# A change to a kernel

A Trainium2 kernel in raw Bass. Each change is traced through the code before it is run; then its result is given, and at the end why.

## The inputs

From the reference program:

~~~python
kernel_name = 'mk_flamingo_gated_d1_seqx_r4_dd8f09'
~~~

The reference program's inputs, by name, type and shape:

~~~text
x: float32 [8, 256, 256]
ctx_1024: float32 [8, 120, 256]
g_xattn: float32 [1]
g_ffn: float32 [1]
L0_xattn_Wq: float32 [256, 16, 16]
L0_xattn_Wk: float32 [256, 4, 16]
L0_xattn_Wv: float32 [256, 4, 16]
L0_xattn_Wo: float32 [16, 256]
L0_ffn_gate_w: float32 [8, 256]
L0_ffn_gate_up_proj: float32 [8, 2048, 256]
L0_ffn_down_proj: float32 [8, 256, 1024]
~~~

## The kernel

This version passes the check below. Parts that the changes do not touch are left out, as marked.

~~~python
from contextlib import ExitStack
import numpy as np
import concourse.bass as bass
from concourse import mybir
F32 = mybir.dt.float32
F32R = mybir.dt.float32r
BF16 = mybir.dt.bfloat16
I32 = mybir.dt.int32
U32 = mybir.dt.uint32
ALU = mybir.AluOpType
ACT = mybir.ActivationFunctionType
AX = mybir.AxisListType
P = 128
B, S, D = 8, 256, 256
A = 120
KVH, GROUPS, HD = 4, 4, 16
E, I = 8, 1024
T = B * S
NT = T // P
TB = S // P
KC = D // P
HR = 2 * HD
EPS = 1e-5
LEAD = 2
NBLK = (2 * T + LEAD * P + E * (P - 1)) // P
NCOL = NBLK + 5
FULL = 2 * T // P
PAIRS = (FULL - LEAD) // 2
HALF = I // 2
JH = HALF // P
GU = KC * 2 * I
DN = (I // P) * D
RING = 4
CODES = 8 * (E - 2) + 7
PIECE = GU // 2
PIECES_GU = GU // PIECE
CHUNK = 512
assert DN == PIECE
CAP = T + P
SLOTS = E * CAP // P
BEGINS = SLOTS + 2
META = E
XW = D + E + 2
RSTD, SHIFT = E, E + 1
KEEP = 16
SETS = ((0, 1), (2, 3), (4, 5), (6,), (7,))
KEYS = ((0, 1), (1, 4), (4, 8))
SET_OF = {b: g for g, s in enumerate(SETS) for b in s}
ENDS = {s[-1]: g for g, s in enumerate(SETS)}
NS = len(SETS)
LEAD_SET = 1
assert E * (P - 1) + LEAD * P < CAP and FULL % 2 == 0 and LEAD == 2
PAIR = KVH // 2
RANK_AT = KVH * A
QUAD = P // KVH
assert HD + E <= QUAD and A < P
INV_AT = D + E
PICKS = 2 * TB
DEPTH = 4
WOG_AT = 160
CONSTS = {}
# ... lines 62 to 70 left out
NCONST = _const_columns()
NKV = 2 * KC * P + KC * KVH * HD + KC * E + 2
NWQ = KC * GROUPS * P
def build_program(nc, x_d, xT_d, ctx_d, kvw_d, wq_d, wo_d, woT_d, gu_d, dn_d, const_d, out_d):
    rows_d = nc.dram_tensor("rows_scratch", (T + P, XW), F32, kind="Internal").ap()
    ctx = ExitStack()
    with ctx:
        def sb(name, shape, dt=F32):
            return ctx.enter_context(nc.sbuf_tensor(name, shape, dt))
        def sem(name):
            return ctx.enter_context(nc.semaphore(name))
# ... lines 82 to 91 left out
        ones = sb("ones", [P, P])
# ... lines 93 to 127 left out
        chosen = sb("chosen", [P, NT + 1, E], BF16)
        before_bf = sb("before_bf", [P, P], BF16)
        hole_bf = sb("hole_bf", [P, 1, E], BF16)
        hole = sb("hole", [P, 1])
        token_lead = sb("token_lead", [P, LEAD], I32)
        lead_expert = sb("lead_expert", [P, 1], I32)
        first_silu = sb("first_silu", [P, 1])
        ones_bf = sb("ones_bf", [P, P], BF16)
        base_bf = sb("base_bf", [P, 1, E], BF16)
        slot_i = sb("slot_i", [P, 2, NT, 2], I32)
        slot_f = sb("slot_f", [P, 2, NT, 2])
        slot, place = slot_f[:, 0, :, :], slot_f[:, 1, :, :]
        value = sb("value", [P, NT, 2])
# ... lines 141 to 176 left out
        late = xT_all[:, :, :].rearrange("p k n -> p (k n)")
# ... lines 178 to 195 left out
        misc = ctx.enter_context(nc.psum_tensor("misc", [P, 512], F32))
        qbank = ctx.enter_context(nc.psum_tensor("qbank", [P, 512], F32))
        sc = ctx.enter_context(nc.psum_tensor("sc", [P, TB, 512], F32))
        pT = ctx.enter_context(nc.psum_tensor("pT", [P, TB, 512], F32))
        att = ctx.enter_context(nc.psum_tensor("att", [P, TB, 512], F32))
        bank = [misc[:, :], qbank[:, :]] + [sc[:, i, :] for i in range(TB)] + [pT[:, i, :] for i in range(TB)] + [att[:, i, :] for i in range(TB)]
        o_ps, rden_ps = misc[:, 0:S], misc[:, S:2 * S]
        def score_ps(j, hh):
            at = (PAIR * j + hh % PAIR) * A
            return sc[:, hh // PAIR, at:at + A]
        inv_ps = att[:, 0, INV_AT:INV_AT + BEGINS]
        tab_ps = att[0:1, 1, D:D + 5 * NCOL]
        assert D + 5 * NCOL <= 512 - 3 * E
        count_ps = sc[:, 1, RANK_AT:RANK_AT + E]
        lead_inv_ps = qbank[:, 0:BEGINS]
        last_inv_ps = att[:, 1, 0:BEGINS]
        rank_ps = sc[:, 0, RANK_AT:RANK_AT + 4 * E].rearrange("p (t e) -> p t e", e=E)
        last_rank_ps = att[:, 1, 512 - 3 * E:512].rearrange("p (t e) -> p t e", e=E)
        def c(name, n=P):
            a, b = CONSTS[name]
            return const[0:n, a:b]
        ident = c("ident")
        const_in, masks_in, wkv_in, wq_in, wo_in, woT_in = (
            sem(n) for n in ("const_in", "masks_in", "wkv_in", "wq_in", "wo_in", "woT_in"))
# ... lines 220 to 234 left out
        chosen_ready, rank_psum, slot_ready, value_ready, gap_ready, odds_ready, row_ready = (
            sem(n) for n in ("chosen_ready", "rank_psum", "slot_ready", "value_ready", "gap_ready", "odds_ready",
                             "row_ready"))
        hits_ready, last_hits, upto_ready, inverted, token_at_ready, rows_out, rows_filler, out_init, zero_out = (
            sem(n) for n in ("hits_ready", "last_hits", "upto_ready", "inverted", "token_at_ready", "rows_out", "rows_filler",
                             "out_init", "zero_out"))
        rows_tabled, tab_psum, tables_ready, all_landed = (
            sem(n) for n in ("rows_tabled", "tab_psum", "tables_ready", "all_landed"))
# ... lines 243 to 246 left out
        w_hi, w_lo, w_lo_first = sem("w_hi"), sem("w_lo"), sem("w_lo_first")
        x_loaded = [sem(f"x_loaded{p}") for p in range(2)]
# ... lines 249 to 251 left out
        x_staged, xT_made, xT_hi, xT_split = (sem(n) for n in ("x_staged", "xT_made", "xT_hi", "xT_split"))
# ... lines 253 to 255 left out
        def x_bank(s):
            return bank[4 + s] if isinstance(s, int) and s < LEAD else bank[7]
        def gu_part(where, part, col, n):
            flat = gu[:, :, :, :].rearrange("p s q n -> p (s q n)")
            return flat[:, bass.ds(where * (2 * GU) + (part * GU + col), n)]
        def dn_part(where, part, col, n):
            flat = dn[:, :, :, :].rearrange("p s q n -> p (s q n)")
            return flat[:, bass.ds(where * (2 * DN) + (part * DN + col), n)]
        def piece_of(where, part, p):
            return gu_part(where, part, p * PIECE, PIECE) if p < 2 else dn_part(where, part, 0, DN)
        def chunk_of(part, p, n):
            if p < 2:
                return gu[:, 0, part, p * PIECE + n * CHUNK:p * PIECE + (n + 1) * CHUNK]
            return dn[:, 0, part, n * CHUNK:(n + 1) * CHUNK]
        def rank_bank(g):
            return last_rank_ps if g == NS - 1 else rank_ps
        def tiles_of(g):
            return TB * SETS[g][0], TB * (SETS[g][-1] + 1)
        x_v = x_d[0:T, :].rearrange("(t p) d -> p t d", p=P)
        SPAN = 2 * S
        EARLY_CONST = CONSTS["before"][0]
        def load_xT(eng, g):
            eng.dma_start(xT_all[:, :, SPAN * g:SPAN * (g + 1)], xT_d[:, :, SPAN * g:SPAN * (g + 1)])\
               .then_inc(xT_in[g], 16)
        def load_x(eng, b):
            eng.dma_start(x[:, TB * b:TB * b + TB, :], x_v[:, TB * b:TB * b + TB, :]).then_inc(x_in[b], 16)
        @block.sync
        def _(sp):
            sp.dma_start(kvw[:, :], kvw_d).then_inc(wkv_in, 16)
            sp.dma_start(heads[:, :], wq_d).then_inc(wq_in, 16)
            load_xT(sp, 0)
            load_x(sp, 0)
            load_x(sp, 1)
            load_xT(sp, 1)
            def load_piece(q):
                e, p = divmod(q, 3)
                if e >= 1:
                    sp.wait_ge(w_lo, q - 2)
                src = gu_d[e][:, p * PIECE:(p + 1) * PIECE] if p < 2 else dn_d[e]
                sp.dma_start(wraw[:, p * PIECE:(p + 1) * PIECE], src).then_inc(w_in[p], 16)
            load_x(sp, 2)
            load_x(sp, 3)
            sp.dma_start(const[:, EARLY_CONST:NCONST], const_d[:, EARLY_CONST:NCONST]).then_inc(masks_in, 16)
            load_piece(0)
            load_xT(sp, 2)
# ... lines 301 to 306 left out
            load_x(sp, 7)
            sp.dma_start(out_d[0:P, :], x_d[T:T + P, 0:D]).then_inc(zero_out, 16)
            sp.dma_start(rows_d[0:P, :], x_d[T:T + P, :]).then_inc(rows_filler, 16)
            out_v = out_d[P:P + T, :].rearrange("(t p) d -> p t d", p=P)
            rows_v = rows_d[P:P + T, :].rearrange("(t p) d -> p t d", p=P)
            def store_rows(g):
                a, z = TB * SETS[g][0], TB * (SETS[g][-1] + 1)
                sp.wait_ge(row_ready, g + 1)
                sp.wait_ge(rstd2_ready, z if g < NS - 2 else 2 * B)
                sp.dma_start(rows_v[:, a:z, :], x[:, a:z, :]).then_inc(lead_rows_out if g <= LEAD_SET else rows_out, 16)
            for b in range(B):
                if b - 2 in ENDS:
                    store_rows(ENDS[b - 2])
                sp.wait_ge(x2_ready, b + 1)
                sp.dma_start(out_v[:, TB * b:TB * b + TB, :], x[:, TB * b:TB * b + TB, 0:D]).then_inc(out_init, 16)
                if 3 <= b <= 4:
                    load_piece(b)
            store_rows(NS - 2)
            store_rows(NS - 1)
            for q in range(5, 3 * E):
                load_piece(q)
            sp.wait_ge(out_init, 16 * B)
            sp.wait_ge(zero_out, 16)
            sp.wait_ge(all_landed, 1)
            sp.wait_ge(loads_ended, 1)
        @block.gpsimd
        def _(pool):
            nc.gpsimd.memset(ones[:, :], 1.0).then_inc(fills, 1)
            nc.gpsimd.memset(ones_bf[:, :], 1.0).then_inc(fills, 1)
            nc.gpsimd.memset(expo[:, :], -0.5).then_inc(fills, 1)
# ... lines 337 to 344 left out
            def split_low(e, p):
                pool.wait_ge(w_hi, 3 * e + (p + 1))
                where = e & 1
                nc.gpsimd.tensor_tensor(piece_of(where, 1, p), wraw[:, p * PIECE:(p + 1) * PIECE],
                                        piece_of(where, 0, p), ALU.subtract).then_inc(w_lo, 1)
            def split_low_first(p, a=0, z=PIECE // CHUNK):
                pool.wait_ge(w_hi, p + 1)
                for n in range(a, z):
                    nc.gpsimd.tensor_tensor(chunk_of(1, p, n), wraw[:, p * PIECE + n * CHUNK:p * PIECE + (n + 1) * CHUNK],
                                            chunk_of(0, p, n), ALU.subtract).then_inc(w_lo_first, 1)
            n_step = [0]
            def power(var, b, n, out, sig):
# ... lines 357 to 361 left out
            def score_scale(b, n):
                pool.wait_ge(moments1, TB * (b + n))
                power(mv, b, n, rs[:, TB * b:TB * (b + n)], rs_ready)
            def second_norm(g):
                a, n = SETS[g][0], len(SETS[g])
                pool.wait_ge(moments2, TB * (a + n))
                rstd = x[:, TB * a:TB * (a + n), D + RSTD]
                power(mv2, a, n, rstd, rstd2_ready)
                pool.wait_ge(rstd2_ready, 2 * a + n)
                tmp = mean_rstd[:, g % 2, 0:TB * n]
                n_step[0] += 1
                nc.gpsimd.tensor_tensor(tmp, mv2[:, TB * a:TB * (a + n), 0], rstd, ALU.mult).then_inc(pool_step, 1)
                pool.wait_ge(pool_step, n_step[0])
                nc.gpsimd.tensor_scalar(x[:, TB * a:TB * (a + n), D + SHIFT], tmp, -1.0, None, ALU.mult)\
                  .then_inc(rstd2_ready, n)
            def last_rstds():
                a, n = SETS[NS - 2][0], 2
                pool.wait_ge(moments2, TB * (a + n))
                pool.wait_ge(rstd2_ready, 2 * a)
                power(mv2, a, n, x[:, TB * a:TB * (a + n), D + RSTD], rstd2_ready)
            def share_out(g):
                a, z = tiles_of(g)
                n = z - a
                pool.wait_ge(chosen_ready, g + 1)
                pool.wait_ge(odds_ready, g + 1)
                if g >= 1:
                    pool.wait_ge(row_ready, g)
                n_step[0] += 1
                nc.gpsimd.tensor_tensor(wpart[:, 0:n, :, :], pick[:, a:z, :, :],
                                        odds[:, a:z, :].rearrange("p t (k o) -> p t k o", o=1).broadcast_to([P, n, 2, E]),
                                        ALU.mult).then_inc(pool_step, 1)
                pool.wait_ge(pool_step, n_step[0])
                nc.gpsimd.tensor_tensor(x[:, a:z, D:D + E], wpart[:, 0:n, 0, :], wpart[:, 0:n, 1, :], ALU.add)\
                  .then_inc(row_ready, 1)
            def place_values(g):
                a, z = tiles_of(g)
                pool.wait_ge(slot_ready, g + 1)
                nc.gpsimd.tensor_tensor(
                    value[:, a:z, :], c("token")[:, a:z].rearrange("p (t o) -> p t o", o=1).broadcast_to([P, z - a, 2]),
                    place[:, a:z, :], ALU.subtract).then_inc(value_ready, 1)
                pool.wait_ge(value_ready, g + 1)
            def mark_places(b):
                if b >= DEPTH:
                    pool.wait_ge(inverted, b - DEPTH + 1)
                for i in range(PICKS):
                    t, k = TB * b + i // 2, i % 2
                    ins = nc.gpsimd.tensor_scalar(at_place[b % DEPTH][:, i, :], c("place"), place[:, t, k:k + 1],
                                                  value[:, t, k:k + 1], ALU.is_equal, ALU.mult)
                ins.then_inc(hits_ready, 1)
            def column(s):
                return pool.value_load(tab[0:1, 4, bass.ds(s, 1)], min_val=0, max_val=SLOTS - 1)
            def keep_index(into, s, i):
                nc.gpsimd.tensor_copy(into[:, i:i + 1], token_at[:, bass.ds(column(s), 1)]).then_inc(index_kept, 1)
            def gather(s, q, index, ready=T):
                if not isinstance(s, int) or s >= 2:
# ... lines 417 to 419 left out
                nc.gpsimd.indirect_dma_start(out=xg[:, q, :], out_offset=None, in_=rows_d[0:P + ready, :],
                                             in_offset=bass.IndirectOffsetOnAxis(ap=index, axis=0)).then_inc(x_loaded[q], 16)
            def gather_lead():
                pool.wait_ge(lead_ready, 1)
                pool.wait_ge(rows_filler, 16)
                pool.wait_ge(lead_rows_out, 16 * (LEAD_SET + 1))
                for s in range(LEAD):
                    gather(s, s % 2, token_lead[:, s:s + 1], ready=S * (SETS[LEAD_SET][-1] + 1))
            score_scale(0, 1)
            score_scale(1, 1)
            score_scale(2, 2)
            pool.wait_ge(masks_in, 16)
            split_low_first(0)
            for t in range(1, B + 1):
                if t in (2, 4):
                    score_scale(t + 2, 2)
                if t == B:
                    place_values(NS - 2)
                    last_rstds()
                    share_out(NS - 2)
                elif t == B - 1:
                    place_values(NS - 3)
                    for b in SETS[NS - 3]:
                        mark_places(b)
                    share_out(NS - 3)
                elif t - 2 in ENDS:
                    place_values(ENDS[t - 2])
                    for b in SETS[ENDS[t - 2]]:
                        mark_places(b)
                    share_out(ENDS[t - 2])
                    if ENDS[t - 2] == LEAD_SET:
                        split_low_first(2, 0, 2)
                        gather_lead()
                        split_low_first(2, 2, 4)
                        pool.wait_ge(w_lo_first, 3 * (PIECE // CHUNK))
                        pool.sem_inc(w_lo, 1)
                if t - 1 in ENDS and t < B - 1:
                    second_norm(ENDS[t - 1])
                if t == 1:
                    split_low_first(1)
                if t == 4:
                    pool.wait_ge(w_lo_first, 2 * (PIECE // CHUNK))
                    pool.sem_inc(w_lo, 2)
            share_out(NS - 1)
# ... lines 464 to 469 left out
            def middle_piece(s):
                v = pool.value_load(tab[0:1, 1, bass.ds(s, 1)], min_val=0, max_val=CODES)
                with pool.If(v > 0):
                    split_low((v >> 3) + 1, 1)
            def end_pieces(s):
                v = pool.value_load(tab[0:1, 2, bass.ds(s, 1)], min_val=0, max_val=CODES)
                with pool.If(v > 0):
                    for p in range(3):
                        with pool.If((v & (1 << p)) > 0):
                            split_low((v >> 3) + 1, p)
            def step(s, r, lead=False):
                if not lead:
                    middle_piece(s)
                pool.wait_ge(index_kept, s * 2 + 3)
                here, ahead = (r + 1) % RING, (r + 2) % RING
                scatter(s - 1, r, index_out[:, r:r + 1])
                gather(s + 4, here % 2, index_in[:, here:here + 1])
                keep_index(index_out, s, here)
                keep_index(index_in, s + 5, ahead)
                if lead:
                    split_low(1, 1)
                    split_low(1, 2)
                else:
                    end_pieces(s)
                pool.wait_ge(y_added, 16 * s)
                pool.sem_inc(y_free, 1)
# ... lines 496 to 498 left out
            pool.wait_ge(index_kept, 2)
            pool.wait_ge(rows_out, 16 * (NS - 1 - LEAD_SET))
            gather(LEAD, LEAD % 2, index_in[:, LEAD:LEAD + 1])
            pool.wait_ge(tables_ready, 1)
# ... lines 503 to 514 left out
            SURE = (FULL - 1) // RING
# ... lines 516 to 526 left out
            ROUNDS = (NBLK - 1) // RING
# ... lines 528 to 538 left out
        def _(act):
            def load_ctx(g):
                a, z = KEYS[g][0] * A, KEYS[g][1] * A
                act.dma_start(ctxT[:, :, a:z], ctx_d[:, :, a:z]).then_inc(ctx_in[g], 16)
# ... lines 543 to 550 left out
            def split_high(e, p):
                act.wait_ge(w_in[p], (e + 1) * 16)
                where = e & 1
                nc.scalar.activation(piece_of(where, 0, p), wraw[:, p * PIECE:(p + 1) * PIECE],
                                     ACT.Copy).then_inc(w_hi, 1)
# ... lines 556 to 572 left out
            def copy_shares(b):
                act.wait_ge(rden_psum, b + 1)
                if b >= 1:
                    act.wait_ge(oT_ready, b)
                nc.scalar.activation(rdenT[:, :], rden_ps, ACT.Copy).then_inc(rden_copied, 1)
            def copy_v(n, b0, b1, src):
                act.wait_ge(v_psum, n)
                act.wait_ge(fills, 4)
                nc.scalar.activation(v[:, b0:b1, :, 0:HD].rearrange("a b h d -> a (b h) d"),
                                     src.rearrange("a (n d) -> a n d", d=HD), ACT.Copy).then_inc(v_ready, 1)
# ... lines 583 to 590 left out
            def second_odds(g):
                act.wait_ge(gap_ready, g + 1)
                act.wait_ge(rstd2_ready, 2 * SETS[g][0] + len(SETS[g]) if g < NS - 2 else 2 * SETS[NS - 2][0] + 2)
                for t in range(TB * SETS[g][0], TB * (SETS[g][-1] + 1)):
                    ins = nc.scalar.activation(odds[:, t, :], gaps[:, t, :], ACT.Exp, scale=x[:, t, D + RSTD:D + RSTD + 1])
                ins.then_inc(odds_ready, 1)
            def stage(s, q):
                act.wait_ge(x_loaded[q], 16 * ((s >> 1) + 1))
                nc.scalar.activation(xs[:, :], xg[:, q, 0:D], ACT.Identity, scale=xg[:, q, D + RSTD:D + RSTD + 1],
                                     bias=xg[:, q, D + SHIFT:D + SHIFT + 1]).then_inc(x_staged, 1)
                nc.scalar.activation(meta[:, bass.ds((s & (KEEP - 1)) * META, META)], xg[:, q, D:D + META], ACT.Copy)\
                  .then_inc(weights_kept, 1)
            def x_high(s, par):
                act.wait_ge(xT_made, s + 1)
                nc.scalar.activation(xT[:, par, 0, :, :].rearrange("p c t -> p (c t)"), x_bank(s)[:, 0:D],
                                     ACT.Copy).then_inc(xT_hi, 1)
# ... lines 607 to 632 left out
            def gate(s, hf):
                act.wait_ge(gu_made, 2 * s + hf + 1)
                if not isinstance(s, int) or s >= 1:
                    act.wait_ge(h_made, 2 * s + hf - 1)
                nc.scalar.activation(silu[:, hf, :], bank[2 * hf][:, :], ACT.Silu).then_inc(silu_made, 1)
            def h_high(s, hf):
                act.wait_ge(hT_made, 2 * s + hf + 1)
                nc.scalar.activation(hT[:, hf, 0, :], bank[4 + hf][:, :], ACT.Copy).then_inc(hT_hi, 1)
            def middle_piece(s):
                v = act.value_load(tab[0:1, 1, bass.ds(s, 1)], min_val=0, max_val=CODES)
                with act.If(v > 0):
                    split_high((v >> 3) + 1, 1)
            def end_pieces(s):
                v = act.value_load(tab[0:1, 2, bass.ds(s, 1)], min_val=0, max_val=CODES)
                with act.If(v > 0):
                    if not isinstance(s, int) or s >= 1:
                        act.wait_ge(y_made, s)
                    for p in range(3):
                        with act.If((v & (1 << p)) > 0):
                            split_high((v >> 3) + 1, p)
            def step(s, par):
                gate(s, 0)
                h_high(s - 1, 1)
                x_high(s + 1, 1 - par)
                stage(s + 2, par)
                middle_piece(s)
                gate(s, 1)
                h_high(s, 0)
                end_pieces(s)
            nc.scalar.activation(first_silu[:, :], ones[:, 0:1], ACT.Silu)
            gate(0, 0)
            gate(0, 1)
            h_high(0, 0)
            second_odds(NS - 2)
            second_odds(NS - 1)
            gate(1, 0)
            h_high(0, 1)
            split_high(1, 0)
            gate(1, 1)
            stage(2, 0)
            x_high(2, 0)
            h_high(1, 0)
            split_high(1, 1)
            stage(3, 1)
            split_high(1, 2)
            act.wait_ge(tables_ready, 1)
            with act.Fori(0, PAIRS) as i:
                step(i * 2 + LEAD, 0)
# ... lines 681 to 691 left out
            h_high(last, 1)
            act.wait_ge(x_loaded[0], 16 * ((last + 6) >> 1))
            act.wait_ge(x_loaded[1], 16 * ((last + 5) >> 1))
            act.sem_inc(loads_ended, 1)
        @block.tensor
        def _(pe):
# ... lines 698 to 714 left out
            def warm_up(n):
                for _ in range(n):
                    nc.tensor.matmul(qbank[:, 0:P], ones[:, :], ones[:, :], start=True, stop=True)
# ... lines 718 to 771 left out
            def ranks(g):
                a, z = TB * SETS[g][0], TB * (SETS[g][-1] + 1)
                n = z - a
                wide = n + (z == NT)
                if g >= 1:
                    pe.wait_ge(slot_ready, g)
                if g == LEAD_SET + 1:
                    pe.wait_ge(hole_ready, 1)
                pe.wait_ge(exp_done, TB * min(SETS[g][-1] + 3, B))
                if g == NS - 1:
                    pe.wait_ge(x2_ready, B)
                out = rank_bank(g)[:, 0:wide, :].rearrange("p t e -> p (t e)")
                if g == LEAD_SET:
                    pe.wait_ge(chosen_ready, g + 1)
                    for t in range(z):
                        nc.tensor.matmul(count_ps, ones_bf[:, :], chosen[:, t, :], start=(t == 0), stop=(t == z - 1))
                nc.tensor.matmul(out, ones_bf[:, :], base_bf[:, :, :].broadcast_to([P, wide, E]), start=True, stop=False)
                if g > LEAD_SET:
                    nc.tensor.matmul(out, ones_bf[:, :], hole_bf[:, :, :].broadcast_to([P, wide, E]), start=False, stop=False)
                for t in range(a):
                    nc.tensor.matmul(out, ones_bf[:, :], chosen[:, t:t + 1, :].broadcast_to([P, wide, E]),
                                     start=False, stop=False)
                pe.wait_ge(chosen_ready, g + 1)
                for t in range(a, z):
                    later = a + wide - (t + 1)
                    if later:
                        nc.tensor.matmul(rank_bank(g)[:, t + 1 - a:wide, :].rearrange("p t e -> p (t e)"), ones_bf[:, :],
                                         chosen[:, t:t + 1, :].broadcast_to([P, later, E]), start=False, stop=False)
                nc.tensor.matmul(out, before_bf[:, :], chosen[:, a:a + wide, :].rearrange("p t e -> p (t e)"),
                                 start=False, stop=True).then_inc(rank_psum, 1)
            def invert(b, first, last, to):
                if b >= B - 2:
                    pe.wait_ge(last_hits, b - (B - 3))
                else:
                    pe.wait_ge(hits_ready, b + 1)
                pe.wait_ge(upto_ready, b + 1)
                for i in range(PICKS):
                    mm = nc.tensor.matmul(to, at_place[b % DEPTH][:, i, :], upto[:, b % DEPTH, i, :],
                                          start=(b == first and i == 0), stop=(b == last and i == PICKS - 1))
                mm.then_inc(inverted, 1)
# ... lines 812 to 835 left out
            def transpose_x(s):
                pe.wait_ge(x_staged, s + 1)
                if not isinstance(s, int) or s >= 1:
                    pe.wait_ge(xT_split, s)
                for k in range(KC):
                    mm = nc.tensor.transpose(x_bank(s)[:, k * P:(k + 1) * P], xs[:, k * P:(k + 1) * P], ident)
                mm.then_inc(xT_made, 1)
# ... lines 843 to 878 left out
            def expand(s, par, hf, e, between=None):
                if hf == 0:
                    pe.wait_ge(xT_hi, s + 1)
                    pe.wait_ge(w_lo, PIECES_GU if isinstance(s, int) and s < LEAD else (e + 1) * 3)
                if not isinstance(s, int) or s >= 1:
                    pe.wait_ge(h_made, 2 * s + hf - 1)
                where = e & 1
                for k in range(KC):
                    if k == 1 and between is not None:
                        between()
                    for xp, wp in ((0, 0), (0, 1), (1, 0)):
                        if hf == 0 and k == 0 and xp == 1:
                            pe.wait_ge(xT_split, s + 1)
                        for n, col in ((0, hf * HALF), (1, I + hf * HALF)):
                            mm = nc.tensor.matmul(bank[2 * hf + n][:, :], xT[:, par, xp, k, :],
                                                  gu_part(where, wp, k * 2 * I + col, HALF),
                                                  start=(k == 0 and xp == 0 and wp == 0), stop=(k == KC - 1 and xp == 1))
                mm.then_inc(gu_made, 1)
            def transpose_h(s, hf):
                pe.wait_ge(h_made, 2 * s + hf + 1)
                if not isinstance(s, int) or s >= 1:
                    pe.wait_ge(hT_split, 2 * s + hf - 1)
                for j in range(JH):
                    mm = nc.tensor.transpose(bank[4 + hf][:, j * P:(j + 1) * P], h[:, hf, j * P:(j + 1) * P], ident)
                mm.then_inc(hT_made, 1)
            def contract(s, hf, e):
                pe.wait_ge(hT_split, 2 * s + hf + 1)
                if isinstance(s, int) and s == 0 and hf == 0:
                    pe.wait_ge(w_lo, 3)
                if hf == 0 and (not isinstance(s, int) or s >= 1):
                    pe.wait_ge(y_out, s)
                where = e & 1
                for j in range(JH):
                    for hp, wp in ((0, 0), (0, 1), (1, 0)):
                        mm = nc.tensor.matmul(bank[6][:, 0:D], hT[:, hf, hp, j * P:(j + 1) * P],
                                              dn_part(where, wp, (hf * JH + j) * D, D),
                                              start=(hf == 0 and j == 0 and hp == 0 and wp == 0),
                                              stop=(hf == 1 and j == JH - 1 and hp == 1))
                if hf == 1:
                    mm.then_inc(y_made, 1)
            def expert_of(s):
                return pe.value_load(tab[0:1, 0, bass.ds(s, 1)], min_val=0, max_val=E - 1)
            def step(s, par):
                e = expert_of(s)
                expand(s, par, 0, e)
                e_before = expert_of(s - 1)
                transpose_h(s - 1, 1)
                contract(s - 1, 0, e_before)
                transpose_x(s + 1)
                expand(s, par, 1, e)
                transpose_h(s, 0)
                contract(s - 1, 1, e_before)
            def ranks_and_second_rows():
                ranks(NS - 2)
                transpose_x(1)
            def last_ranks():
                ranks(NS - 1)
            def turn_tables():
                pe.wait_ge(rows_tabled, 1)
                for k in range(5):
                    mm = nc.tensor.matmul(tab_ps[:, k * NCOL:(k + 1) * NCOL], tab_rows[:, k:k + 1], ident[:, 0:NCOL],
                                          start=True, stop=True)
                mm.then_inc(tab_psum, 1)
            late = SETS[NS - 3][0]
            pe.wait_ge(lead_expert_set, 1)
            e = pe.value_load(lead_expert[0:1, 0:1], min_val=0, max_val=E - 1)
            expand(0, 0, 0, e, between=ranks_and_second_rows)
            pe.wait_ge(slot_ready, NS - 1)
            expand(0, 0, 1, e, between=last_ranks)
            transpose_h(0, 0)
            expand(1, 1, 0, e)
            transpose_h(0, 1)
            pe.wait_ge(ends_read, 1)
            for b in SETS[NS - 3]:
                invert(b, late, B - 1, last_inv_ps)
            contract(0, 0, e)
            invert(B - 2, late, B - 1, last_inv_ps)
            invert(B - 1, late, B - 1, last_inv_ps)
            expand(1, 1, 1, e)
            transpose_h(1, 0)
            contract(0, 1, e)
            turn_tables()
            transpose_x(2)
            pe.wait_ge(tables_ready, 1)
# ... lines 963 to 980 left out
        def _(dve):
            V = nc.vector
            n_step = [0]
            def link(ins):
                n_step[0] += 1
                ins.then_inc(dve_step, 1)
                dve.wait_ge(dve_step, n_step[0])
            def moments(b, of, into, sig):
# ... lines 989 to 994 left out
            def first_moments(b):
                dve.wait_ge(x_in[b], 16)
                moments(b, stats, mv, moments1)
# ... lines 998 to 1026 left out
            def normalise_o(b):
                dve.wait_ge(o_psum, b + 1)
                if b >= 1:
                    dve.wait_ge(att_psum, b)
                V.tensor_tensor(oT[:, :], o_ps, rdenT[:, :], ALU.mult).then_inc(oT_ready, 1)
# ... lines 1032 to 1040 left out
            def best_two(b):
                dve.wait_ge(att_psum, b + 1)
                for j in range(TB):
                    V.max(top[:, TB * b + j, :], att[:, j, D:D + E]).then_inc(dve_step, 1)
                    n_step[0] += 1
                dve.wait_ge(dve_step, n_step[0])
                V.tensor_tensor(ties[:, TB * b:TB * (b + 1), :, :],
                                att[:, :, D:D + E].rearrange("p j (k e) -> p j k e", k=1).broadcast_to([P, TB, 2, E]),
                                top[:, TB * b:TB * (b + 1), 0:2].rearrange("p j (k e) -> p j k e", e=1)
                                .broadcast_to([P, TB, 2, E]), ALU.is_equal).then_inc(top_done, 1)
            def choose(g):
                a, z = tiles_of(g)
                dve.wait_ge(top_done, SETS[g][-1] + 1)
                n = z - a
                both = ties[:, a:z, :, :]
                link(V.tensor_tensor(both, both, c("prio").rearrange("p (o q e) -> p o q e", o=1, q=1)
                                     .broadcast_to([P, n, 2, E]), ALU.mult))
                def first_of(k):
                    link(V.tensor_reduce(best[:, 0:n, 0], ties[:, a:z, k, :], AX.X, ALU.max))
                    link(V.tensor_tensor(pick[:, a:z, k, :], ties[:, a:z, k, :], best[:, 0:n, :].broadcast_to([P, n, E]),
                                         ALU.is_equal))
                first_of(0)
                link(V.scalar_tensor_tensor(out=ties[:, a:z, 1, :], in0=pick[:, a:z, 0, :], scalar=-2.0 * E,
                                            in1=ties[:, a:z, 1, :], op0=ALU.mult, op1=ALU.add))
                first_of(1)
                V.tensor_tensor(chosen[:, a:z, :], pick[:, a:z, 0, :], pick[:, a:z, 1, :], ALU.add)\
                 .then_inc(chosen_ready, 1)
            def add_residual(b):
                rows = x[:, TB * b:TB * b + TB, 0:D]
                V.tensor_tensor(rows, att[:, :, 0:D], rows, ALU.add).then_inc(x2_ready, 1)
            def second_moments(b):
                dve.wait_ge(x2_ready, b + 1)
                moments(b, stats2, mv2, moments2)
            def logit_gap(g):
                a, z = tiles_of(g)
                V.tensor_tensor(gaps[:, a:z, :], top[:, a:z, 0:2], top[:, a:z, 0:1].broadcast_to([P, z - a, 2]),
                                ALU.subtract).then_inc(gap_ready, 1)
            def ranks_of_picks(g):
                a, z = tiles_of(g)
                n = z - a
                dve.wait_ge(rank_psum, g + 1)
                link(V.tensor_tensor(prod[:, 0:n, :, :], pick[:, a:z, :, :],
                                     rank_bank(g)[:, 0:n, :].rearrange("p t (o e) -> p t o e", o=1).broadcast_to([P, n, 2, E]),
                                     ALU.mult))
            def leave_hole():
                link(V.tensor_scalar(hole[0:1, :], count_ps[0:1, 0:1], -1.0, float(LEAD * P), ALU.mult, ALU.add))
                V.tensor_scalar(hole_bf[0:1, 0, 0:1], hole[0:1, :], 0.0, None, ALU.max).then_inc(hole_ready, 1)
            def slots(g):
                a, z = tiles_of(g)
                n = z - a
                whole = lambda ap, i: ap[:, i, a:z, :].rearrange("p t k -> p (t k)")
                with nc.allow_low_precision(reason="whole numbers below 2 ** 24"):
                    link(V.tensor_reduce(whole(slot_i, 0), prod[:, 0:n, :, :].rearrange("p t k e -> p (t k) e"),
                                         AX.X, ALU.add))
                link(V.tensor_scalar(whole(slot_i, 1), whole(slot_i, 0), P - 1, None, ALU.bitwise_and))
                V.tensor_copy(slot_f[:, :, a:z, :], slot_i[:, :, a:z, :]).then_inc(slot_ready, 1)
            def mark_slots(b):
                dve.wait_ge(slot_ready, SET_OF[b] + 1)
                if b >= DEPTH:
                    dve.wait_ge(inverted, b - DEPTH + 1)
                V.tensor_tensor(upto[:, b % DEPTH, :, :],
                                c("begin").rearrange("p (o n) -> p o n", o=1).broadcast_to([P, PICKS, BEGINS]),
                                slot[:, TB * b:TB * (b + 1), :].rearrange("p t (k o) -> p (t k) o", o=1)
                                .broadcast_to([P, PICKS, BEGINS]), ALU.is_le).then_inc(upto_ready, 1)
            def value_of_last():
                a, z = tiles_of(NS - 1)
                dve.wait_ge(slot_ready, NS)
                link(V.tensor_tensor(
                    value[:, a:z, :], c("token")[:, a:z].rearrange("p (t o) -> p t o", o=1).broadcast_to([P, z - a, 2]),
                    place[:, a:z, :], ALU.subtract))
            def mark_places(b):
                dve.wait_ge(inverted, b - DEPTH + 1)
                for i in range(PICKS):
                    t, k = TB * b + i // 2, i % 2
                    ins = V.tensor_scalar(at_place[b % DEPTH][:, i, :], c("place"), place[:, t, k:k + 1],
                                          value[:, t, k:k + 1], ALU.is_equal, ALU.mult)
                ins.then_inc(last_hits, 1)
            def last_shifts():
                a, n = SETS[NS - 2][0], 2
                rows = slice(TB * a, TB * (a + n))
                dve.wait_ge(rstd2_ready, 2 * a + n)
                V.scalar_tensor_tensor(out=x[:, rows, D + SHIFT], in0=mv2[:, rows, 0], scalar=-1.0,
                                       in1=x[:, rows, D + RSTD], op0=ALU.mult, op1=ALU.mult).then_inc(rstd2_ready, n)
            def add_places(g):
                dve.wait_ge(inverted, SETS[g][-1] + 1)
                if g == 0:
                    link(V.tensor_copy(from_begin, inv_ps))
                else:
                    inverse = lead_inv_ps if g == LEAD_SET else last_inv_ps
                    link(V.tensor_tensor(from_begin, inverse, from_begin, ALU.add))
            def find_tokens():
                add_places(NS - 1)
                V.scalar_tensor_tensor(out=token_at[:, :], in0=from_begin[:, 0:SLOTS], scalar=c("filler"),
                                       in1=from_begin[:, 1:SLOTS + 1], op0=ALU.add, op1=ALU.subtract).then_inc(token_at_ready, 1)
            def x_low(s, par):
                dve.wait_ge(xT_hi, s + 1)
                V.tensor_tensor(xT[:, par, 1, :, :].rearrange("p c t -> p (c t)"), x_bank(s)[:, 0:D],
                                xT[:, par, 0, :, :].rearrange("p c t -> p (c t)"), ALU.subtract).then_inc(xT_split, 1)
            def product(s, hf):
                dve.wait_ge(silu_made, 2 * s + hf + 1)
                if not isinstance(s, int) or s >= 1:
                    dve.wait_ge(hT_made, 2 * s + hf - 1)
                V.tensor_tensor(h[:, hf, :], silu[:, hf, :], bank[2 * hf + 1][:, :], ALU.mult).then_inc(h_made, 1)
            def h_low(s, hf):
                dve.wait_ge(hT_hi, 2 * s + hf + 1)
                V.tensor_tensor(hT[:, hf, 1, :], bank[4 + hf][:, :], hT[:, hf, 0, :], ALU.subtract)\
                 .then_inc(hT_split, 1)
            def weigh(s, last=False):
                e = dve.value_load(tab[0:1, 0, bass.ds(s, 1)], min_val=0, max_val=E - 1)
                dve.wait_ge(weights_kept, s + 1)
                kept = meta[:, bass.ds((s & (KEEP - 1)) * META, E)]
                V.tensor_reduce(den[:, :], kept, AX.X, ALU.add).then_inc(den_made, 1)
                dve.wait_ge(den_made, s * 2 + 1)
                V.reciprocal(den[:, :], den[:, :]).then_inc(den_made, 1)
                dve.wait_ge(den_made, s * 2 + 2)
                scale = weight[:, s & 1:(s & 1) + 1] if isinstance(s, int) else weight[:, bass.ds(s & 1, 1)]
                V.tensor_scalar(scale, meta[:, bass.ds((s & (KEEP - 1)) * META + e, 1)], den[:, 0:1], tg[:, 1:2],
                                ALU.mult, ALU.mult).then_inc(weight_made, 1)
                dve.wait_ge(weight_made, s + 1)
                dve.wait_ge(y_made, s + 1)
                if last:
                    dve.wait_ge(y_free, s + RING)
                else:
                    dve.wait_ge(y_free, s + 1)
                out = y[:, 0, :] if last else y[:, :, :].rearrange("p r d -> p (r d)")[:, bass.ds((s & (RING - 1)) * D, D)]
                V.tensor_scalar(out, bank[6][:, 0:D], scale, None, ALU.mult).then_inc(y_out, 1)
# ... lines 1167 to 1227 left out
                    link(V.tensor_copy(before_bf[:, :], c("before")))
# ... lines 1229 to 1255 left out
                        if t + 3 < B:
                            first_moments(t + 3)
            x_low(0, 0)
            best_two(B - 1)
            logit_gap(NS - 1)
            add_residual(B - 1)
            ranks_of_picks(NS - 2)
            slots(NS - 2)
            x_low(1, 1)
            choose(NS - 1)
            product(0, 0)
            second_moments(B - 2)
            second_moments(B - 1)
            ranks_of_picks(NS - 1)
            V.tensor_copy(ends_f[:, :], last_rank_ps[:, TB, :]).then_inc(ends_read, 1)
            slots(NS - 1)
            value_of_last()
            product(0, 1)
            h_low(0, 0)
            dve.wait_ge(value_ready, NS - 1)
            mark_places(B - 2)
            mark_slots(B - 2)
            last_shifts()
            mark_places(B - 1)
            mark_slots(B - 1)
            dve.wait_ge(ends_read, 1)
            cmp_ = count_area.rearrange("p (e n) -> p e n", e=E)
            link(V.tensor_tensor(cmp_, ends_f[:, :].rearrange("p (e o) -> p e o", o=1).broadcast_to([P, E, NT]),
                                 c("limits").rearrange("p (e n) -> p e n", e=E), ALU.is_gt))
            link(V.tensor_reduce(nblk[:, :], cmp_, AX.X, ALU.add))
            cum = count_area[:, 0:E * E].rearrange("p (e n) -> p e n", e=E)
            link(V.tensor_tensor(cum, c("upto_it").rearrange("p (e n) -> p e n", e=E),
                                 nblk[:, :].rearrange("p (o e) -> p o e", o=1).broadcast_to([P, E, E]), ALU.mult))
            link(V.tensor_reduce(endblk[:, :], cum, AX.X, ALU.add))
            link(V.tensor_scalar(skip[:, :], nblk[:, :], -1.0, float(CAP // P), ALU.mult, ALU.add))
            find_tokens()
            product(1, 0)
            h_low(0, 1)
            def aside(ins):
                n_step[0] += 1
                ins.then_inc(dve_step, 1)
            aside(V.tensor_scalar(by_row[:, 0, :], endblk[:, :], c("row"), None, ALU.is_le))
            aside(V.scalar_tensor_tensor(out=by_row[:, 1, :], in0=endblk[:, :], scalar=c("row"), in1=skip[:, :],
# ... lines 1299 to 1307 left out
            link(V.tensor_tensor(code_first[:, :], code_first[:, :], c("first"), ALU.add))
# ... lines 1309 to 1313 left out
                                         op0=ALU.add, op1=ALU.mult))
            aside(V.tensor_copy(tab_rows[:, 1:2], row_sum[:, 3:4]))
            aside(V.tensor_scalar(last_block[:, :], endblk[:, E - 1:E], -1.0, None, ALU.add))
            link(V.tensor_tensor(tab_rows[:, 2:3], row_sum[:, 2:3], row_sum[:, 3:4], ALU.add))
            dve.sem_inc(rows_tabled, 1)
            product(1, 1)
            h_low(1, 0)
            dve.wait_ge(tab_psum, 1)
            V.tensor_copy(tab[0:1, :, :], tab_ps.rearrange("o (k s) -> o k s", k=5)).then_inc(tables_ready, 1)
            x_low(2, 0)
            dve.wait_ge(tables_ready, 1)
            weigh(0)
            def step(s, par):
                product(s, 0)
                h_low(s - 1, 1)
                x_low(s + 1, 1 - par)
                product(s, 1)
                h_low(s, 0)
                weigh(s - 1)
# ... lines 1333 to 1349 left out
    def put(name, value):
        a, b = CONSTS[name]
        out[:, a:b] = value
# ... lines 1353 to 1381 left out
def kernel(**inputs):
# ... lines 1383 to 1392 left out
    def by_chunk(a):
        return a.reshape(KC, P, -1).transpose(1, 0, 2).reshape(P, -1)
# ... lines 1395 to 1421 left out
    aps = [nc.dram_tensor(f"in_{k}", a.shape, mybir.dt.from_np(a.dtype), kind="ExternalInput").ap() for k, a in arrays.items()]
    out = nc.dram_tensor("out", (T + P, D), F32, kind="ExternalOutput").ap()
# ... lines 1424 to 1427 left out
~~~

## The check

Each version is built for the chip and then run in the instruction-level simulator with its race detector on. The run must end, and the outputs must be finite and agree with the reference within bounds. A version can fail by a data race, a semaphore race, a deadlock, NaN or inf, wrong values, a read of memory that it has not written, or a refusal by the build. The simulator fills memory that was never written with NaN and refuses most reads of bytes that still belong to an earlier tile. The race detector takes semaphore waits and drains, with what follows from them, as order. Queue order serves between TensorE's matmuls and transposes, except in the row-tile case below; on another engine it does not order a compute instruction's write after an earlier compute instruction's read, whatever the distance. It also counts as data races, when nothing orders them, two engines on one PSUM bank and 32-partition quadrant, reads included; two matmuls from different row tiles of one tiling mode into one bank and quadrant; and two Pool instructions in which different Q7 cores both read or both write the same 16 partitions, the cores being counted from each operand's start partition. A wait on an engine's compute instruction covers its earlier compute instructions. Most reads of SBUF or PSUM bytes last written under another tensor's name are refused, padding included.

## Change 1, to the kernel above

~~~diff
--- before.py
+++ after.py
@@ -131,7 +131,7 @@
         hole = sb("hole", [P, 1])
         token_lead = sb("token_lead", [P, LEAD], I32)
         lead_expert = sb("lead_expert", [P, 1], I32)
-        first_silu = sb("first_silu", [P, 1])
+        first_silu = sb("first_silu", [P, 2])
         ones_bf = sb("ones_bf", [P, P], BF16)
         base_bf = sb("base_bf", [P, 1, E], BF16)
         slot_i = sb("slot_i", [P, 2, NT, 2], I32)
@@ -204,12 +204,13 @@
             at = (PAIR * j + hh % PAIR) * A
             return sc[:, hh // PAIR, at:at + A]
         inv_ps = att[:, 0, INV_AT:INV_AT + BEGINS]
-        tab_ps = att[0:1, 1, D:D + 5 * NCOL]
-        assert D + 5 * NCOL <= 512 - 3 * E
+        tab_ps = att[0:1, 0, D:D + 5 * NCOL]
+        assert D + 5 * NCOL <= 512
         count_ps = sc[:, 1, RANK_AT:RANK_AT + E]
         lead_inv_ps = qbank[:, 0:BEGINS]
         last_inv_ps = att[:, 1, 0:BEGINS]
         rank_ps = sc[:, 0, RANK_AT:RANK_AT + 4 * E].rearrange("p (t e) -> p t e", e=E)
+        late_rank_ps = pT[:, 0, RANK_AT:RANK_AT + 4 * E].rearrange("p (t e) -> p t e", e=E)
         last_rank_ps = att[:, 1, 512 - 3 * E:512].rearrange("p (t e) -> p t e", e=E)
         def c(name, n=P):
             a, b = CONSTS[name]
@@ -268,7 +269,7 @@
                 return gu[:, 0, part, p * PIECE + n * CHUNK:p * PIECE + (n + 1) * CHUNK]
             return dn[:, 0, part, n * CHUNK:(n + 1) * CHUNK]
         def rank_bank(g):
-            return last_rank_ps if g == NS - 1 else rank_ps
+            return last_rank_ps if g == NS - 1 else late_rank_ps if g == NS - 2 else rank_ps
         def tiles_of(g):
             return TB * SETS[g][0], TB * (SETS[g][-1] + 1)
         x_v = x_d[0:T, :].rearrange("(t p) d -> p t d", p=P)
@@ -317,12 +318,14 @@
             for b in range(B):
                 if b - 2 in ENDS:
                     store_rows(ENDS[b - 2])
+                if b == B - 1:
+                    store_rows(NS - 2)
+                    store_rows(NS - 1)
                 sp.wait_ge(x2_ready, b + 1)
                 sp.dma_start(out_v[:, TB * b:TB * b + TB, :], x[:, TB * b:TB * b + TB, 0:D]).then_inc(out_init, 16)
                 if 3 <= b <= 4:
                     load_piece(b)
-            store_rows(NS - 2)
-            store_rows(NS - 1)
+            sp.wait_ge(x_loaded[0], 32)
             for q in range(5, 3 * E):
                 load_piece(q)
             sp.wait_ge(out_init, 16 * B)
@@ -400,14 +403,15 @@
                     value[:, a:z, :], c("token")[:, a:z].rearrange("p (t o) -> p t o", o=1).broadcast_to([P, z - a, 2]),
                     place[:, a:z, :], ALU.subtract).then_inc(value_ready, 1)
                 pool.wait_ge(value_ready, g + 1)
-            def mark_places(b):
-                if b >= DEPTH:
+            def mark_places(b, first=0, end=PICKS):
+                if b >= DEPTH and first == 0:
                     pool.wait_ge(inverted, b - DEPTH + 1)
-                for i in range(PICKS):
+                for i in range(first, end):
                     t, k = TB * b + i // 2, i % 2
                     ins = nc.gpsimd.tensor_scalar(at_place[b % DEPTH][:, i, :], c("place"), place[:, t, k:k + 1],
                                                   value[:, t, k:k + 1], ALU.is_equal, ALU.mult)
-                ins.then_inc(hits_ready, 1)
+                if end == PICKS:
+                    ins.then_inc(hits_ready, 1)
             def column(s):
                 return pool.value_load(tab[0:1, 4, bass.ds(s, 1)], min_val=0, max_val=SLOTS - 1)
             def keep_index(into, s, i):
@@ -433,26 +437,29 @@
             for t in range(1, B + 1):
                 if t in (2, 4):
                     score_scale(t + 2, 2)
-                if t == B:
-                    place_values(NS - 2)
+                if t == B - 1:
+                    place_values(NS - 3)
+                    mark_places(B - 4)
+                    mark_places(B - 3, 0, PICKS // 2)
                     last_rstds()
+                    mark_places(B - 3, PICKS // 2)
+                    share_out(NS - 3)
                     share_out(NS - 2)
-                elif t == B - 1:
-                    place_values(NS - 3)
-                    for b in SETS[NS - 3]:
-                        mark_places(b)
-                    share_out(NS - 3)
-                elif t - 2 in ENDS:
+                elif t < B and t - 2 in ENDS and ENDS[t - 2] == LEAD_SET:
+                    place_values(LEAD_SET)
+                    mark_places(SETS[LEAD_SET][0])
+                    share_out(LEAD_SET)
+                    mark_places(SETS[LEAD_SET][1])
+                    split_low_first(2, 0, 1)
+                    gather_lead()
+                    split_low_first(2, 1, 4)
+                    pool.wait_ge(w_lo_first, 3 * (PIECE // CHUNK))
+                    pool.sem_inc(w_lo, 1)
+                elif t < B and t - 2 in ENDS:
                     place_values(ENDS[t - 2])
                     for b in SETS[ENDS[t - 2]]:
                         mark_places(b)
                     share_out(ENDS[t - 2])
-                    if ENDS[t - 2] == LEAD_SET:
-                        split_low_first(2, 0, 2)
-                        gather_lead()
-                        split_low_first(2, 2, 4)
-                        pool.wait_ge(w_lo_first, 3 * (PIECE // CHUNK))
-                        pool.sem_inc(w_lo, 1)
                 if t - 1 in ENDS and t < B - 1:
                     second_norm(ENDS[t - 1])
                 if t == 1:
@@ -659,19 +666,20 @@
                 gate(s, 1)
                 h_high(s, 0)
                 end_pieces(s)
-            nc.scalar.activation(first_silu[:, :], ones[:, 0:1], ACT.Silu)
+            nc.scalar.activation(first_silu[:, 0:1], ones[:, 0:1], ACT.Silu)
             gate(0, 0)
             gate(0, 1)
-            h_high(0, 0)
             second_odds(NS - 2)
             second_odds(NS - 1)
+            h_high(0, 0)
+            nc.scalar.activation(first_silu[:, 1:2], ones[:, 0:1], ACT.Silu)
             gate(1, 0)
             h_high(0, 1)
             split_high(1, 0)
             gate(1, 1)
+            h_high(1, 0)
             stage(2, 0)
             x_high(2, 0)
-            h_high(1, 0)
             split_high(1, 1)
             stage(3, 1)
             split_high(1, 2)
@@ -780,6 +788,8 @@
                 pe.wait_ge(exp_done, TB * min(SETS[g][-1] + 3, B))
                 if g == NS - 1:
                     pe.wait_ge(x2_ready, B)
+                if g == NS - 2:
+                    pe.wait_ge(xT_split, 1)
                 out = rank_bank(g)[:, 0:wide, :].rearrange("p t e -> p (t e)")
                 if g == LEAD_SET:
                     pe.wait_ge(chosen_ready, g + 1)
@@ -931,8 +941,6 @@
             def ranks_and_second_rows():
                 ranks(NS - 2)
                 transpose_x(1)
-            def last_ranks():
-                ranks(NS - 1)
             def turn_tables():
                 pe.wait_ge(rows_tabled, 1)
                 for k in range(5):
@@ -943,17 +951,15 @@
             pe.wait_ge(lead_expert_set, 1)
             e = pe.value_load(lead_expert[0:1, 0:1], min_val=0, max_val=E - 1)
             expand(0, 0, 0, e, between=ranks_and_second_rows)
-            pe.wait_ge(slot_ready, NS - 1)
-            expand(0, 0, 1, e, between=last_ranks)
+            expand(0, 0, 1, e)
+            ranks(NS - 1)
             transpose_h(0, 0)
             expand(1, 1, 0, e)
             transpose_h(0, 1)
             pe.wait_ge(ends_read, 1)
-            for b in SETS[NS - 3]:
+            for b in range(late, B):
                 invert(b, late, B - 1, last_inv_ps)
             contract(0, 0, e)
-            invert(B - 2, late, B - 1, last_inv_ps)
-            invert(B - 1, late, B - 1, last_inv_ps)
             expand(1, 1, 1, e)
             transpose_h(1, 0)
             contract(0, 1, e)
@@ -1103,7 +1109,7 @@
                                 slot[:, TB * b:TB * (b + 1), :].rearrange("p t (k o) -> p (t k) o", o=1)
                                 .broadcast_to([P, PICKS, BEGINS]), ALU.is_le).then_inc(upto_ready, 1)
             def value_of_last():
-                a, z = tiles_of(NS - 1)
+                a, z = tiles_of(NS - 2)[0], NT
                 dve.wait_ge(slot_ready, NS)
                 link(V.tensor_tensor(
                     value[:, a:z, :], c("token")[:, a:z].rearrange("p (t o) -> p t o", o=1).broadcast_to([P, z - a, 2]),
@@ -1259,25 +1265,26 @@
             best_two(B - 1)
             logit_gap(NS - 1)
             add_residual(B - 1)
+            second_moments(B - 2)
+            second_moments(B - 1)
+            choose(NS - 1)
             ranks_of_picks(NS - 2)
             slots(NS - 2)
             x_low(1, 1)
-            choose(NS - 1)
             product(0, 0)
-            second_moments(B - 2)
-            second_moments(B - 1)
             ranks_of_picks(NS - 1)
             V.tensor_copy(ends_f[:, :], last_rank_ps[:, TB, :]).then_inc(ends_read, 1)
             slots(NS - 1)
             value_of_last()
+            last_shifts()
+            mark_places(B - 2)
+            mark_slots(B - 2)
             product(0, 1)
             h_low(0, 0)
-            dve.wait_ge(value_ready, NS - 1)
-            mark_places(B - 2)
-            mark_slots(B - 2)
-            last_shifts()
             mark_places(B - 1)
             mark_slots(B - 1)
+            product(1, 0)
+            find_tokens()
             dve.wait_ge(ends_read, 1)
             cmp_ = count_area.rearrange("p (e n) -> p e n", e=E)
             link(V.tensor_tensor(cmp_, ends_f[:, :].rearrange("p (e o) -> p e o", o=1).broadcast_to([P, E, NT]),
@@ -1288,8 +1295,6 @@
                                  nblk[:, :].rearrange("p (o e) -> p o e", o=1).broadcast_to([P, E, E]), ALU.mult))
             link(V.tensor_reduce(endblk[:, :], cum, AX.X, ALU.add))
             link(V.tensor_scalar(skip[:, :], nblk[:, :], -1.0, float(CAP // P), ALU.mult, ALU.add))
-            find_tokens()
-            product(1, 0)
             h_low(0, 1)
             def aside(ins):
                 n_step[0] += 1
@@ -1317,10 +1322,10 @@
             link(V.tensor_tensor(tab_rows[:, 2:3], row_sum[:, 2:3], row_sum[:, 3:4], ALU.add))
             dve.sem_inc(rows_tabled, 1)
             product(1, 1)
-            h_low(1, 0)
             dve.wait_ge(tab_psum, 1)
             V.tensor_copy(tab[0:1, :, :], tab_ps.rearrange("o (k s) -> o k s", k=5)).then_inc(tables_ready, 1)
             x_low(2, 0)
+            h_low(1, 0)
             dve.wait_ge(tables_ready, 1)
             weigh(0)
             def step(s, par):
~~~

### Trace

1. The hunks in order.
- `first_silu` grows to `[P, 2]`.
- `tab_ps` moves from att bank 1 to att bank 0, and its assert changes. `late_rank_ps` is new in pT bank 0 at `RANK_AT`; `rank_bank(3)` selects it.
- SP: `store_rows(3)` and `store_rows(4)` move before the b=7 output store. A wait `x_loaded[0] >= 32` precedes `load_piece(5)`.
- Pool: `mark_places` takes a range. `last_rstds` and `share_out(3)` move to t=7, `place_values(3)` goes, and the lead branch is reordered.
- ACT: `second_odds` moves before `h_high(0, 0)`, a second Silu is added, and `h_high(1, 0)` moves before `stage(2, 0)`.
- PE: `ranks(3)` waits `xT_split >= 1`. `ranks(4)` moves after `expand(0, 0, 1)`, the explicit `slot_ready` wait goes, and all inverts precede `contract(0, 0)`.
- DVE: `value_of_last` covers sets 3 and 4. Moments, choose, shifts, marks, `find_tokens`, `product(1, 0)` and `h_low(1, 0)` move.

2. Is pT bank 0 free when `ranks(3)` writes it? The bank list is misc, qbank, sc0, sc1, pT0, pT1, att0, att1, so `x_bank(0)` is pT0. Its readers are `x_high(0)` and `x_low(0, 0)`; the latter waits on the former and raises `xT_split` to 1. `pe.wait_ge(xT_split, 1)` covers both. Columns: RANK_AT = 4·120 = 480, and 480+32 = 512. The next writer is `transpose_h(0, 0)`, which waits `h_made >= 1`. `product(0, 0)` follows `ranks_of_picks(3)` on DVE, so that wait covers the read. `transpose_x(1)` writes pT1.

3. Does `expand(0, 0, 1)` overwrite sc0 too early without `slot_ready >= 4`? sc0 now last holds ranks of set 2, whose reader precedes `slot_ready` 3. `ranks(3)` executes `pe.wait_ge(slot_ready, g)` with g=3, inside the preceding expand. The exponentials are covered by `exp_done >= 16`, since min(6+3, 8)·2 = 16. `count_ps` was read before `hole_ready`, awaited at g=2. Closed.

4. `ranks(4)` writes att1 columns 488 to 511. It waits `slot_ready >= 4`, `x2_ready >= 8` and `chosen_ready >= 5`. `add_residual(7)` gives x2 = 8 and comes after `best_two(7)`, so DVE's reads of att are over. `choose(4)` now stands ahead of `ranks_of_picks(3)` on DVE and needs only `top_done` 8. Later, `invert(4)` with start=True clears bits in att1; `ends_read`, raised after both reads of the rank bank, precedes it.

5. `tab_ps` in att0: NBLK = 5368 // 128 = 41, NCOL = 46, and 256 + 230 = 486 fits in 512. The same bank holds the y of `contract(0, *)` in columns 0 to 255. Does start=True spoil it? The Trainium skill's PSUM page says the flag clears bits over the bank, not data, and `contract(0, 1)` has ended its group. `weigh(0)` reads y after `tables_ready`. PE's next bank 6 write waits `tables_ready` and `y_out`. `transpose_x(2)` goes to att1, whose last reader, `find_tokens`, precedes `rows_tabled`, which `turn_tables` awaits; its reading instruction is linked. DVE's copy from att0 and PE's transpose into att1 are different banks.

6. Pool at t=7. `mark_places(4)` waits `inverted >= 1`, `mark_places(5, 0, 2)` waits 2, and the second half starts at 2 and relies on that same wait. The instruction for i=3 increments `hits_ready`, once per b, so counts 5 and 6 stand. `last_rstds` waits `moments2 >= 16` and `rstd2_ready >= 12`; three sets of two blocks give 4 each, the third by `second_norm(2)` at t=6. DVE reaches the moments of blocks 6 and 7 before `choose(4)`, without needing `row_ready` 3 or `hits_ready` 6. `share_out(3)` needs `odds_ready` 4: ACT runs `second_odds(3)` after `gate(0, 1)`, which needs only PE's two expands. No cycle. At t=8 no branch runs, and `share_out(4)` follows the loop.

7. Who supplies `value` for tiles 12 to 15? `value_of_last` takes a = 12, z = 16 after `slot_ready >= 5`, linked, before DVE's `mark_places(6)`. Pool's remaining writes cover tiles 0 to 11. `value_ready` ends at 3, and its removed DVE wait was for 4. `last_shifts` waits `rstd2_ready >= 14` (12 plus 2 from Pool), and raises it to 16, as SP expects.

8. DVE, PE and ACT around the inverts. `mark_places(6)` waits `inverted >= 3`, which blocks 0 to 3 supply earlier. `product(0, 1)` needs `silu_made` 2; `h_low(0, 0)` needs ACT's `h_high(0, 0)`, which follows `second_odds(4)`, whose waits (`gap_ready` 5, `rstd2_ready` 14) do not need it. `mark_places(7)` follows, then `product(1, 0)` with `silu_made` 3 from `expand(1, 1, 0)`, which PE issues before the inverts. The inverts need `last_hits` 2 and `upto_ready` 8, both before `find_tokens`, which needs `inverted` 8. `contract(0, 1)` needs `h_low(0, 1)`, which follows `find_tokens`; no loop.

9. Could `h_high(1, 0)` overwrite hT half 0 in use? It waits `hT_made` 3 from `transpose_h(1, 0)`, issued after `contract(0, 0)` and itself waiting `hT_split >= 1`. Delaying `h_low(1, 0)` past `x_low(2, 0)` is also tested: `transpose_x(2)` does not need `hT_split` 3. `contract(1, 0)` and `transpose_h(2, 0)` both wait for 3, so bank 4 is not overwritten early.

10. SP. `store_rows(4)` needs `row_ready` 5 and `rstd2_ready` 16, neither of which depends on the b=7 output store. The rows counted are sets 2, 3, 4, so `rows_out` 48 is reached. `x_loaded[0] >= 32` is block 0 plus block 2; `gather(2)` follows `index_kept` and `rows_out`. Piece 5 feeds `split_high(1, 2)`, after `stage(3, 1)`, and Pool's `split_low(1, 2)`, so the delay blocks nothing ahead of `gather(2)`. Pieces 3 and 4 were loaded at b=3 and 4. Gather's own waits are partly left out.

11. Lead branch: `mark_places(3)` now follows `share_out(1)`, hence `odds_ready` 2. Whether ACT's `second_odds(1)` could stand behind work that needs PE's `invert(3)` depends on loop lines left out; the printed lines show no such dependence. `split_low_first` still covers chunks 0, then 1 to 3, giving `w_lo_first` 12.

12. The second Silu reads `ones[:, 0:1]`, filled by Pool and awaited through `fills` by ACT's earlier `copy_v`, and writes its own column. `find_tokens` before the `count_area` scratch uses `token_at` and `from_begin`; any aliasing is declared in unprinted lines and nothing printed suggests it.

13. No fault followed from the printed lines. The riskiest new access is `ranks(3)` into pT0 beside the x transposes, closed by `pe.wait_ge(xT_split, 1)` before it and `h_made` after it. Remaining doubt lies in the unprinted loop orders, for a deadlock at step 11. The forecast is a pass.

Verdict before the run: it passes the check (chance of passing: 82 in 100).

### Result

The version passed the check. It also gave the right result on a Trainium2 chip.

## Why change 1 passed

A near version failed with a data race:

~~~text
PsumBankConflict: PSUM bank conflict (core 0): DVE READ(att) and the earlier PE WRITE(att) both use PSUM bank 7, partitions 0-31, and nothing orders them: the earlier instruction is PE instruction #428 and engine DVE is only synchronized with PE instructions through #426.
Prior Instruction I-5177 :  PE Matmult out=[dt.float32@att_set+640:[[1024, 128], [1, 128]]] in=[dt.float32@const_set:[[1269, 128], [1, 128]], dt.float32@xT_all_set+788:[[4096, 128], [1, 128]]] start_tensor_calc=True stop_tensor_calc=True is_transpose=True tile_size=(128, 128) tile_position=(0, 0)  update:S[xT_made]++1
[cut]
~~~

From that version to this one:

~~~diff
--- before.py
+++ after.py
@@ -205,6 +205,6 @@
             return sc[:, hh // PAIR, at:at + A]
         inv_ps = att[:, 0, INV_AT:INV_AT + BEGINS]
-        tab_ps = att[0:1, 1, D:D + 5 * NCOL]
-        assert D + 5 * NCOL <= 512 - 3 * E
+        tab_ps = att[0:1, 0, D:D + 5 * NCOL]
+        assert D + 5 * NCOL <= 512
         count_ps = sc[:, 1, RANK_AT:RANK_AT + E]
         lead_inv_ps = qbank[:, 0:BEGINS]
~~~

The easiest break was DVE's table copy meeting `transpose_x(2)`. PE issues that right after `turn_tables()`, and `x_bank(2)` is bank 7, att bank 1. DVE waits only `tab_psum` before reading `tab_ps`; that covers the five table matmuls, not the transposes. The line that keeps it right is `tab_ps = att[0:1, 0, D:D + 5 * NCOL]`: the read is in bank 6, and PE's next bank 6 write waits `tables_ready`.

The near version differs only in keeping `tab_ps` in att bank 1. Its message puts PE's write at `att_set+640` = 512+128, the second transpose half (k = 1). DVE is synchronized through #426, likely the last table matmul, and #428 is unordered. The message does not name the DVE reader, but the diff settles it: only `tab_ps` moves, and its only printed reader is `V.tensor_copy(tab[0:1, :, :], ...)`.

The kernel before the change had the same bank. There ACT ran `x_high(2, 0)`, which waits `xT_made` 3, before `h_high(1, 0)`, and DVE ran `h_low(1, 0)` before the copy, so the copy followed the transposes. This change reverses both orders and moves the bank instead. The deciding rule, two engines on one bank and quadrant even in disjoint columns, stands in the stated check, the message and the Trainium skill's PSUM page.

The trace in hindsight. The forecast was right. Step 5 decided it: "DVE's copy from att0 and PE's transpose into att1 are different banks". It did not note that the moved `h_low(1, 0)` and `h_high(1, 0)` removed the old order; step 9 tested those moves only for hT and bank 4. The recount agrees: 41 blocks, 46 columns, end at 486, waits 14 and 16, `rows_out` 48. Step 13 ranked `ranks(3)` into pT0 as riskiest; the near run failed at step 5's place instead. Steps 6 (`power`), 10 (gather's waits), 11 (loop orders) and 12 (`copy_v` calls, aliasing) rested partly on left-out lines. The pass settles step 11's deadlock doubt and step 12's aliasing doubt for the simulator; the chip run gave the right result.

To carry over. When a change moves waits on one engine past a PSUM read, check which other engine's write to that bank those waits had been ordering, even at disjoint columns. Here the tables' bank moved with the reordering; a wait in place of the old order would also serve.
